# A change to a kernel

A Trainium2 kernel in raw Bass. Each change is traced through the code before it is run; then its result is given, and at the end why.

## The inputs

From the reference program:

~~~python
kernel_name = 'mk_flamingo_gated_d2_seqx_r4_ec4d10'
~~~

The reference program's inputs, by name, type and shape:

~~~text
x: float32 [4, 1024, 256]
ctx_1024: float32 [4, 77, 256]
mask_BxSxS2_bk0: bool [4, 1024, 77]
mask_1x1xSxS2_bk0: bool [1, 1, 1024, 77]
g_xattn: float32 [2]
g_ffn: float32 [2]
L0_xattn_Wq: float32 [256, 256]
L0_xattn_Wk: float32 [256, 256]
L0_xattn_Wv: float32 [256, 256]
L0_ffn_A: float32 [6, 100, 16]
L0_ffn_B: float32 [6, 16, 256]
L0_ffn_w_gate: float32 [256, 6]
L0_ffn_wt_w: float32 [256, 256]
L0_ffn_wt_b: float32 [256]
L0_ffn_wd_w: float32 [256, 256]
L0_ffn_wd_b: float32 [256]
L0_ffn_scale: float32 [1]
L1_xattn_Wv: float32 [16, 16]
L1_xattn_Wk: float32 [16, 16]
L1_xattn_Wq: float32 [16, 16]
L1_xattn_Wo: float32 [256, 256]
L1_xattn_bo: float32 [256]
L1_ffn_g_info: float32 [12, 2, 256]
L1_ffn_W_qkv: float32 [256, 768]
L1_ffn_W_proj: float32 [256, 256]
L1_ffn_b_proj: float32 [256]
~~~

## The kernel

This version passes the check below. Parts that the changes do not touch are left out, as marked.

~~~python
from contextlib import ExitStack
import numpy as np
import concourse.bass as bass
from concourse import mybir
F32 = mybir.dt.float32
BF16 = mybir.dt.bfloat16
U8 = mybir.dt.uint8
ALU = mybir.AluOpType
ACT = mybir.ActivationFunctionType
AX = mybir.AxisListType.X
B, S, C = 4, 1024, 256
KX = 77
# ... lines 13 to 15 left out
P = 128
# ... lines 17 to 20 left out
UNITS = B * 4
# ... lines 22 to 27 left out
def build_program(nc, ins, out):
    ctx = ExitStack()
    with ctx:
# ... lines 31 to 48 left out
        small = sb("small", [P, 544])
# ... lines 50 to 53 left out
        at = [0]
        def w(n):
            at[0] += n
            assert at[0] <= 4608
            return W[:, at[0] - n:at[0]]
# ... lines 59 to 108 left out
        mx0 = small[0:KX, 0:4]
        nb0 = small[0:KX, 4:8]
        den0 = small[0:KX, 8:12]
        rd0 = small[0:KX, 12:16]
        graw = small[:, 16:20]
# ... lines 114 to 130 left out
        gmx = small[:, 32:64]
        eq6 = small[:, 64:256].rearrange("p (i e) -> p i e", e=E)
        gm2 = small[:, 256:288]
        wtie = small[:, 288:294]
        amx = small[:, 296:328].rearrange("p (i o) -> p i o", o=1)
        asum = small[:, 328:360].rearrange("p (i o) -> p i o", o=1)
        arec = small[:, 360:392].rearrange("p (i o) -> p i o", o=1)
        fscale = small[:, 392:393]
# ... lines 139 to 184 left out
        Mn = small[:, 464:496].bitcast(BF16).rearrange("p (u q j) -> p u q j", u=2, q=8)
        rc1 = small[:, 528:544].rearrange("p (q j) -> p q j", q=4)
# ... lines 187 to 261 left out
        mro = XNf[0:16, 1024:1152].bitcast(BF16).rearrange("p (u n) -> p u n", u=2)
# ... lines 263 to 345 left out
        s_turn = sem("turn_filled")
        s_tfree = sem("pair_free")
        s_bfree = sem("small_turn_free")
# ... lines 349 to 366 left out
        def add_tiles(n):
            for a in left[:n]:
                PROLOGUE.append(("tile", a))
                if a == 15:
                    PROLOGUE.append(("rows", 0))
            del left[:n]
        for b in range(B):
# ... lines 374 to 380 left out
            PROLOGUE.append(("register sum", b))
            add_tiles(1)
        add_tiles(2)
        assert not left
        SHIFT = 2
        ORDER = [(n + SHIFT) % 16 for n in range(16)]
        PLAN = [[("tile", n)] for n in range(32)]
        PLAN[2].insert(0, ("rows", 1))
        PLAN[18].insert(0, ("rows", 0))
        PLAN_LAST = [[] for _ in range(32)]
        PLAN_LAST[2].append(("rows", 1))
        PAIRS0 = 33
        TURNS = sum(len(x) for x in PLAN)
        SMALL = [("rows", 1), ("rows", 0)]
        def small_turn(u, what, arg):
            return 2 * u + SMALL.index((what, arg))
        USERS = [("score", n) for n in range(4 * SHIFT)]
        for u in range(UNITS):
            last = u + 1 == UNITS
            for n, s in enumerate(ORDER):
                if s >= SHIFT or not last:
                    v = u if s >= SHIFT else u + 1
                    USERS += [("score", 64 * v + 4 * s + h) for h in range(4)]
                for what, arg in (PLAN_LAST if last else PLAN)[2 * n] + (PLAN_LAST if last else PLAN)[2 * n + 1]:
                    if what != "tile":
                        USERS.append(("small", small_turn(u, what, arg)))
        PLACE = {x: i for i, x in enumerate(USERS)}
        def third_bank(what, n):
            return bank(4 + PLACE[what, n] % 3)
# ... lines 410 to 416 left out
        def _(sp):
# ... lines 418 to 427 left out
            for i, n in enumerate(("g_xattn", "g_ffn")):
# ... lines 429 to 440 left out
            sp.dma_start(fscale, ins["scale"].rearrange("(a n) -> a n", a=1).to_broadcast([P, 1])).then_inc(s_wf, 16)
# ... lines 442 to 445 left out
            for i, n in enumerate(("wv1T", "wk1T", "wq1")):
# ... lines 447 to 454 left out
            for n, p in enumerate(K_ORDER):
# ... lines 456 to 461 left out
            def load_x_stack(u):
# ... lines 463 to 465 left out
                for n, p in enumerate(Q_ORDER):
# ... lines 467 to 484 left out
            def write_qk(dst, c, filled, written):
                rows = slice(C * (c // 2), C * (c // 2) + C)
                t = slice(512 * (c % 2), 512 * (c % 2) + 512)
                sp.wait_ge(filled, c + 1)
                for a in range(3):
                    sp.dma_start(dst[a, rows, t].rearrange("(j p) n -> p j n", p=P),
# ... lines 491 to 494 left out
            def load_parts(u, j):
                for dst, parts, order in ((QST[j], QP, Q_ORDER), (KST[j], KP, K_ORDER)):
                    for n, a in enumerate(order):
# ... lines 498 to 507 left out
            def load_max_parts(u, j):
                for n, a in enumerate(QM_ORDER):
# ... lines 510 to 514 left out
                for n, a in enumerate(KM_ORDER):
# ... lines 516 to 558 left out
            def store_row(j, half, filled, n, stored):
                sp.wait_ge(filled, n)
                sp.dma_start(MR[half], mro[:, half, :]).then_inc(s_mrw[half], 16)
# ... lines 562 to 570 left out
            def sort_out(u, half):
                b, rows, j = u // 4, 64 * (u % 2), u // 2 % 2
                sp.wait_ge(s_oe2, 2 * u + half + 2)
                for h in range(4):
                    v = slice(rows + 16 * h, rows + 16 * h + 16)
# ... lines 576 to 597 left out
            def body_sp(u, j, last=False, load=True):
                store_row(j, 1, s_bfree, small_turn(u, "rows", 1) + 1, u)
# ... lines 600 to 611 left out
                if not last:
                    store_row(1 - j, 0, s_bfree, small_turn(u, "rows", 0) + 1, u + 1)
# ... lines 614 to 624 left out
            for u in range(UNITS):
                body_sp(u, u % 2, last=u + 1 == UNITS, load=u + 2 < UNITS)
# ... lines 627 to 771 left out
        def _(act):
            act.wait_ge(s_g, 32)
            act.activation(gates[:, :], graw, ACT.Tanh).then_inc(s_gt, 1)
            for n, (dst, i, rows, cols) in enumerate(
# ... lines 776 to 778 left out
                act.copy(dst, bank(i)[0:rows, 0:cols]).then_inc(s_ksc, 1)
# ... lines 780 to 789 left out
            for b in range(B):
                act.wait_ge(s_nb0, 3 * b + 3)
                act.activation(P0[:, b, :], bank(4 + 2 * (b % 2), 2)[0:KX, :], ACT.Exp, bias=nb0[:, b:b + 1],
                               scale=1.0 / 16, accum_out=den0[:, b:b + 1]).then_inc(s_e0, 1)
# ... lines 794 to 824 left out
            for c in range(NC):
                act.wait_ge(s_dl, c + 1)
                act.activation(comb[:, 4 * c:4 * c + 4, :],
                               bank(2 * (c % 2), 2).rearrange("p (i n) -> p i n", i=4), ACT.Exp,
                               scale=fscale).then_inc(s_de, 1)
# ... lines 830 to 868 left out
            for m in range(2 * UNITS):
                if m >= 2:
                    act.wait_ge(s_pv, m - 1)
                for j in range(4):
                    n = 4 * m + j
                    if j == 2 and half_in(m) is not None:
                        part_h(half_in(m), bank(2))
                    act.wait_ge(s_sc, n + 1)
                    act.activation(P1[:, m % 2, j, :], score_bank1(n)[0:KX, :], ACT.Exp,
                                   scale=0.25).then_inc(s_e1, 1)
                if m >= 1:
                    copy_out1(m - 1)
                if m + 2 < 2 * UNITS:
                    stage_rows1(m + 2)
            copy_out1(2 * UNITS - 1)
            for c in range(NC):
                act.wait_ge(s_onT, c + 1)
                if c >= 2:
                    act.wait_ge(s_wo, c - 1)
                act.copy(OnT[:, c % 2], bank(2 * (c % 2), 2).rearrange("p (j t) -> p j t", j=2)).then_inc(s_onc, 1)
            def transpose_copy(c):
                act.wait_ge(s_tr, NC * 4 + c + 1)
                act.copy(XNT3[:, :, 512 * c:512 * c + 512],
                         bank(4, 2).rearrange("p (j t) -> p j t", j=2)).then_inc(s_xt, 1)
            def copy_sums(c):
                act.wait_ge(s_sim, c + 1)
                if c >= 1:
                    act.wait_ge(s_smt, c)
                act.copy(sums, bank(0)).then_inc(s_smc, 1)
            transpose_copy(0)
            for c in range(NC):
                q = q_pair(c).rearrange("p (j t) -> p j t", j=2)
                if c + 1 < NC:
                    transpose_copy(c + 1)
                act.wait_ge(s_qp, c + 1)
                if c >= 2:
                    act.wait_ge(s_qw[c % 2], 48 * (c // 2))
                act.copy(PB2[:, c % 2, 0], q).then_inc(s_qh, 1)
                if c >= 2:
                    act.wait_ge(s_sim, c - 1)
                act.wait_ge(s_qf, c + 1)
                act.activation(Qsq[:, c % 2], Qf[:, c % 2], ACT.Square).then_inc(s_qs, 1)
                if c >= 1:
                    copy_sums(c - 1)
                act.wait_ge(s_qr, c + 1)
                act.copy(PB2[:, c % 2, 1], resQ[:, c % 2]).then_inc(s_qm, 1)
            for c in range(NC):
                act.wait_ge(s_qp, NC + 2 * c + 1)
                if c >= 2:
                    act.wait_ge(s_kw2[c % 2], 48 * (c // 2))
                else:
                    act.wait_ge(s_qw[c % 2], 48 * (NC // 2))
                act.copy(PB2[:, c % 2, 0], k_pair(c).rearrange("p (j t) -> p j t", j=2)).then_inc(s_kh, 1)
                if c == 0:
                    copy_sums(NC - 1)
                act.wait_ge(s_krs, c + 1)
                act.copy(PB2[:, c % 2, 1], resK).then_inc(s_km, 1)
                if c == 1:
                    act.wait_ge(s_smk, 2 * NC)
                    act.activation(rn2, rn2, ACT.Sqrt).then_inc(s_rp, 1)
                    act.preload_act_table_set("natural_log_exp_and_others")
            for b in range(B):
                act.wait_ge(s_rm, 2 * b + 2)
                if b >= 1:
                    act.wait_ge(s_rpt, b)
                act.activation(Pn, bank(4, 2), ACT.Exp, bias=rnm[:, b:b + 1], scale=0.25,
                               accum_out=rden[:, b:b + 1]).then_inc(s_rex, 1)
                act.wait_ge(s_rpt, b + 1)
                if b >= 1:
                    act.wait_ge(s_rv, b)
                act.copy(PnT, bank(6, 2).rearrange("p (k n) -> p k n", k=TB)).then_inc(s_rpc, 1)
            act.wait_ge(s_rv, B)
            def exps(u, s, between=lambda: None):
                act.wait_ge(s_pv2, 16 * u + s + 1)
                for h in range(4):
                    n = 4 * s + h
                    if h == 3:
                        between()
                    act.wait_ge(s_sco, 64 * u + n + 1)
                    act.activation(PR[:, s % 2, h, :], third_bank("score", 64 * u + n), ACT.Exp,
                                   scale=0.25).then_inc(s_sfree, 1)
            def copy_out2(u, half):
                act.wait_ge(s_pv2, 16 * u + 8 * half + 10)
# ... lines 952 to 959 stand in the diff
                    if s >= SHIFT:
                        exps(u, s, between)
                    elif not last:
# ... lines 963 to 968 stand in the diff
            for u in range(UNITS):
                body_act(u, last=u + 1 == UNITS)
        @block.tensor
        def _(pe):
            def keep_warm(i, n):
                for _ in range(n):
                    pe.matmul(bank(i), identB[:, :], identB[:, :].unsqueeze(1).to_broadcast([P, 4, P]),
                              start=True, stop=True)
            pe.wait_ge(s_w0, 64)
            for j in range(2):
                for i in range(2):
                    mm = pe.matmul(bank(4 + j)[:, 0:308], wk0[:, i, P * j:P * j + P], ctxT[:, i, :],
                                   start=(i == 0), stop=(i == 1))
                mm.then_inc(s_ks, 1)
            pe.wait_ge(s_ksc, 2)
            for j in range(2):
                for i in range(2):
                    mm = pe.matmul(bank(6 + j)[:, 0:308], wq0[:, i, P * j:P * j + P], kT0[:, i, :],
                                   start=(i == 0), stop=(i == 1))
                mm.then_inc(s_ks, 1)
            for n in range(2):
                for b in (2 * n, 2 * n + 1):
                    for i in range(2):
                        mm = pe.matmul(bank(4 + n)[0:KX, C * (b % 2):C * (b % 2) + C],
                                       ctxT[:, i, KX * b:KX * b + KX], wv0[:, i, :],
                                       start=(i == 0 and b % 2 == 0), stop=(i == 1), skip_group_check=True)
                mm.then_inc(s_ks, 1)
            def ln_transposes(k, then=lambda c: None):
                pe.wait_ge(s_const, 8)
                for c in range(NC):
                    pe.wait_ge(s_xn, NC * k + c + 1)
                    if NC * k + c >= 2:
                        pe.wait_ge(s_xt, NC * k + c - 1)
                    for j in range(2):
                        for i in range(4):
                            mm = pe.transpose(bank(2 * (c % 2) + j)[:, P * i:P * i + P],
                                              ln_chunk_buf(c)[:, i, P * j:P * j + P], identF[:, :])
                    mm.then_inc(s_tr, 1)
                    then(c)
            def scores0(b):
                pe.wait_ge(s_xt, 2 * b + 2)
                if b < 2:
                    pe.wait_ge(s_ksc, 6)
                else:
                    pe.wait_ge(s_e0, b - 1)
                for q in range(2):
                    for i in range(2):
                        mm = pe.matmul(bank(4 + 2 * (b % 2) + q)[0:KX, :], KW0[:, i, KX * b:KX * b + KX],
                                       XNT[:, i, S * b + 512 * q:S * b + 512 * q + 512],
                                       start=(i == 0), stop=(i == 1))
                mm.then_inc(s_s0, 1)
            ln_transposes(0, lambda c: scores0(c // 2 - 1) if c in (3, 5) else None)
            for b in range(B):
                if 2 <= b + 1 < B:
                    scores0(b + 1)
                if b == 0:
                    pe.wait_ge(s_xt, NC)
                pe.wait_ge(s_v0, b + 1)
                for g in range(4):
                    n = 4 * b + g
                    if n >= 4:
                        pe.wait_ge(s_x1, n - 3)
                    for i in range(2):
                        q = P * (2 * g + i)
                        mm = pe.matmul(bank(g)[:, C * i:C * i + C], P0[:, b, q:q + P], V0s[:, b, :],
                                       start=(i == 0), stop=True, skip_group_check=True)
                    mm.then_inc(s_o0, 1)
            pe.wait_ge(s_wf, 16 * 9)
            pe.wait_ge(s_e0, B)
            for j in range(2):
                for i in range(2):
                    mm = pe.matmul(bank(4 + j)[:, 0:NB16], wtT[:, i, P * j:P * j + P], ballT[:, i, :],
                                   start=(i == 0), stop=(i == 1))
                mm.then_inc(s_ks, 1)
            pe.wait_ge(s_ksc, 8)
            for j in range(2):
                mm = pe.matmul(bank(6)[0:97, 0:C], BWt[:, j, :], wdT[:, j, :], start=(j == 0), stop=(j == 1))
            mm.then_inc(s_ks, 1)
            pe.wait_ge(s_x1, 4 * B)
            pe.wait_ge(s_ksc, 9)
# ... lines 1049 to 1388 left out
            def take_third(what, n):
                place = PLACE[what, n]
                if place >= 3:
                    before, i = USERS[place - 3]
                    pe.wait_ge(s_sfree if before == "score" else s_bfree, i + 1)
                return third_bank(what, n)
            def max_tile(p, a, j):
# ... lines 1396 to 1401 left out
                mm.then_inc(s_turn, 1)
            def max_rows(o, half):
                pe.transpose(o[0:16, 0:P], MX[:, half].rearrange("p j q -> p (j q)"), identF[:, :]).then_inc(s_turn, 1)
# ... lines 1405 to 1422 left out
            def body_pe(u, j, loads, last=False):
                jn = 1 - j
                p = PAIRS0 + 32 * u
                def turns(entries):
                    for what, arg in entries:
                        if what == "tile":
                            max_tile(p + arg, arg, jn)
                        else:
                            o = take_third("small", small_turn(u, what, arg))
                            pe.wait_ge(s_tfree, p + 16 * (1 - arg))
                            max_rows(o, arg)
                if not last:
                    pe.wait_ge(s_mst[jn], 16 * MSTACK_DMAS * loads)
                plan = PLAN_LAST if last else PLAN
                for n, s in enumerate(ORDER):
                    us, js = (u, j) if s >= SHIFT else (u + 1, jn)
                    if s < SHIFT and last:
# ... lines 1440 to 1456 left out
                    if last:
                        project2(n)
                if last:
                    values2(u, 15, j)
            def project2(i):
                c, q = i // 4, i % 4
                n = NC + c
                if i == 0:
                    pe.wait_ge(s_tfree, PAIRS0 + 32 * (UNITS - 1))
# ... lines 1466 to 1481 left out
            for what, arg in PROLOGUE:
                if what == "register scores":
                    register_scores(arg)
                elif what == "register transposes":
                    register_transposes(arg)
                elif what == "register values":
                    register_values(arg)
                elif what == "register sum":
                    register_sum(arg)
                else:
# ... lines 1492 to 1494 left out
                    if what == "tile":
                        max_tile(n, arg, 0)
                    else:
                        o = take_pair(n)
                        pe.wait_ge(s_tfree, n)
                        max_rows(o, arg)
# ... lines 1501 to 1512 left out
            for u in range(UNITS):
                body_pe(u, u % 2, (u + 1) // 2 + 1, last=u + 1 == UNITS)
# ... lines 1515 to 1517 left out
        def _(dve):
            def ln_stats(k, before):
                for b in range(B):
                    before(b)
# ... lines 1522 to 1531 left out
            def ln_chunks(k, chunks, then):
                for c in chunks:
                    dve.wait_ge(s_rs, 2 * (B * k + c // 2) + 2)
                    if NC * k + c >= 2:
                        before = (0, NC, 2 * NC, 4 * NC)[k]
                        dve.wait_ge(s_tr, before + (2 * (c - 1) if k == 2 and c >= 2 else c - 1))
# ... lines 1538 to 1761 left out
            def keep_sums(c):
                dve.wait_ge(s_smt, c + 1)
                for kind, dst in enumerate((rn2, dt2)):
# ... lines 1765 to 1840 left out
            def register_maximum(b):
                dve.wait_ge(s_rq, b + 1)
                dve.tensor_reduce(rmx[:, b:b + 1], bank(4, 2), AX, ALU.max).then_inc(s_rm, 1)
                dve.wait_ge(s_rm, 2 * b + 1)
                dve.tensor_scalar(rnm[:, b:b + 1], rmx[:, b:b + 1], -0.25, None, ALU.mult).then_inc(s_rm, 1)
            for c in range(NC):
                k = k_pair(c).rearrange("p (j t) -> p j t", j=2)
                dve.wait_ge(s_kh, c + 1)
                dve.tensor_copy(KT[:, :, 512 * c:512 * c + 512], k)
                if c >= 1:
                    dve.wait_ge(s_kl, c)
                else:
                    dve.wait_ge(s_sim, NC)
                dve.tensor_tensor(resK, k, PB2[:, c % 2, 0], ALU.subtract).then_inc(s_krs, 1)
                if c == NC - 1:
                    register_maximum(0)
                dve.wait_ge(s_qp, NC + 2 * c + 2)
                if c == 0:
                    dve.wait_ge(s_ql, NC)
                b, t = c // 2, 4 * (c % 2)
                for g in range(4):
                    vv = dve.tensor_copy(V2[:, 4 * b + g, t:t + 4, :],
                                         bank(6, 2).rearrange("p (i n) -> p i n", i=4)[:, :, 64 * g:64 * g + 64])
                vv.then_inc(s_vf, 1)
                class_chain(c)
                if c == 5:
                    register_operands()
            assert ch[0] == CLS_DONE
            def register_masked(b):
                dve.wait_ge(s_rex, b + 1)
                dve.reciprocal(rrd[:, b:b + 1], rden[:, b:b + 1]).then_inc(s_rc2, 1)
                dve.wait_ge(s_rc2, b + 1)
                dve.wait_ge(s_rv, b + 1)
                if b >= 1:
                    dve.wait_ge(s_rsm, b)
                for j in range(2):
                    v = slice(64 * j, 64 * j + 64)
                    dve.scalar_tensor_tensor(omk[v, j].rearrange("p (g d) -> p g d", g=8),
                                             bank(6)[v, 0:P].rearrange("p (g d) -> p g d", g=8), rrd[v, b:b + 1],
                                             rmask[v].unsqueeze(2).to_broadcast([64, 8, D]), ALU.mult,
                                             ALU.mult).then_inc(s_rk, 1)
            def register_kept(b):
                dve.wait_ge(s_rsm, b + 1)
                dve.tensor_scalar(regT[:, :, b, :], bank(7)[:, 0:2 * REG].rearrange("p (j r) -> p j r", j=2), 0.5,
                                  None, ALU.mult).then_inc(s_rgn, 1)
            def turn_wait(n):
                dve.wait_ge(s_turn, n + 1)
            def reduce_tile(n, p, a):
                half, q, h = a // 16, a // 4 % 4, a % 4
                turn_wait(n)
                dve.tensor_reduce(MX[:, half, h, q:q + 1], bank(2 * ((p + 1) % 2), 2), AX, ALU.max).then_inc(s_tfree, 1)
            def rows_turn(n, o, half, free):
                turn_wait(n)
                dve.tensor_scalar(mro[:, half, :], o[0:16, 0:P], -1.0, None, ALU.mult).then_inc(free, 1)
            def invert_sums(k, half):
                dve.wait_ge(s_dd2[half], 48 * k + 16)
                dve.reciprocal(Rd2[:, half, :], Rd2[:, half, :]).then_inc(s_rc2, 1)
            n = 0
            for what, arg in PROLOGUE:
                if what == "register scores":
                    register_maximum(arg)
                elif what == "register values":
                    register_masked(arg)
                elif what == "register sum":
                    register_kept(arg)
                elif what == "tile":
                    reduce_tile(n, n, arg)
                    n += 1
                elif what == "rows":
                    dve.wait_ge(s_rq, B)
                    rows_turn(n, bank(2 * ((n + 1) % 2)), arg, s_tfree)
                    n += 1
            for i in range(LEAD):
                reduce_tile(n + i, n + i, 32 - LEAD + i)
            def body_dve(u, last=False):
                n = PAIRS0 + TURNS * u
                for what, arg in sum(PLAN_LAST if last else PLAN, []):
                    if what == "tile":
                        if arg == 24 and u >= 2 and u % 2 == 0:
                            for half in range(2):
# ... lines 1921 to 1927 stand in the diff
                    o = OT2[:, j, batches, 0:REG]
                    dve.scalar_tensor_tensor(o, o, 0.5, regT[:, j, batches, :], ALU.mult, ALU.add).then_inc(s_avg, 1)
            def x4_chunk(c):
                dve.wait_ge(s_wo, NC + c + 1)
                dve.wait_ge(s_xb, B + c // 2 + 1)
                xs = X[:, 4 * c:4 * c + 4, :]
                dve.scalar_tensor_tensor(xs, bank(2 * (c % 2), 2).rearrange("p (i n) -> p i n", i=4),
                                         gates[:, 3:4], xs, ALU.mult, ALU.add).then_inc(s_x3, 1)
            for u in range(UNITS):
                if u + 1 == UNITS:
                    dve.wait_ge(s_nd2, 4 * (B - 1))
                    average_registers(slice(0, B - 1))
                body_dve(u, last=u + 1 == UNITS)
            x4_chunk(0)
            invert_sums(UNITS // 2 - 1, 0)
            for c in range(1, 3):
                x4_chunk(c)
            dve.wait_ge(s_nd2, UNITS - 1)
            average_registers(slice(B - 1, B))
            for c in range(3, 5):
                x4_chunk(c)
            invert_sums(UNITS // 2 - 1, 1)
            for c in range(5, NC):
                x4_chunk(c)
def kernel(**inputs):
    import numpy as _np
    import concourse.bacc as _bacc
    from concourse import mybir as _mybir
    from concourse.bass_utils import run_bass_kernel_spmd as _run
    i = {k: _np.asarray(v) for k, v in inputs.items()}
    lay = {
        "x": i["x"],
        "ctxT": i["ctx_1024"].transpose(2, 0, 1).reshape(C, B * KX),
        "wk0T": i["L0_xattn_Wk"].T,
        "wq0": i["L0_xattn_Wq"],
        "wv0T": i["L0_xattn_Wv"].T,
        "mask0T": i["mask_BxSxS2_bk0"].transpose(0, 2, 1),
        "mask1T": i["mask_1x1xSxS2_bk0"][0, 0].T,
        "g_xattn": i["g_xattn"],
        "g_ffn": i["g_ffn"],
        "w_gate": i["L0_ffn_w_gate"],
        "ballT": i["L0_ffn_B"].transpose(2, 0, 1).reshape(C, E * R),
        "AT": i["L0_ffn_A"].transpose(0, 2, 1).reshape(E * R, L),
        "A1": i["L0_ffn_A"].transpose(1, 0, 2).reshape(L, E * R),
        "wtT": i["L0_ffn_wt_w"].T,
        "wt_b": i["L0_ffn_wt_b"],
        "wdT": i["L0_ffn_wd_w"].T,
        "wd_b": i["L0_ffn_wd_b"],
        "scale": i["L0_ffn_scale"],
        "wv1T": i["L1_xattn_Wv"].T,
        "wk1T": i["L1_xattn_Wk"].T,
        "wq1": i["L1_xattn_Wq"],
        "wo1T": i["L1_xattn_Wo"].T,
        "bo1": i["L1_xattn_bo"],
        "g_info": i["L1_ffn_g_info"],
        "wqkv": i["L1_ffn_W_qkv"],
        "wproj": i["L1_ffn_W_proj"],
        "bproj": i["L1_ffn_b_proj"],
    }
    nc = _bacc.Bacc("TRN2", target_bir_lowering=False, num_devices=1)
    arrays, args = {}, {}
    for name, a in lay.items():
        a = _np.ascontiguousarray(a)
        arrays[f"in_{name}"] = a
        args[name] = nc.dram_tensor(f"in_{name}", a.shape, _mybir.dt.from_np(a.dtype), kind="ExternalInput").ap()
    out = nc.dram_tensor("out_0", (B, S, C), F32, kind="ExternalOutput").ap()
    build_program(nc, args, out)
    r = _run(nc, [arrays], core_ids=[0])
    return r.results[0]["out_0"]
~~~

## The check

Each version is built for the chip and then run in the instruction-level simulator with its race detector on. The run must end, and the outputs must be finite and agree with the reference within bounds. A version can fail by a data race, a semaphore race, a deadlock, NaN or inf, wrong values, a read of memory that it has not written, or a refusal by the build. The simulator fills memory that was never written with NaN and refuses most reads of bytes that still belong to an earlier tile. The race detector takes semaphore waits and drains, with what follows from them, as order. Queue order serves between TensorE's matmuls and transposes, except in the row-tile case below; on another engine it does not order a compute instruction's write after an earlier compute instruction's read, whatever the distance. It also counts as data races, when nothing orders them, two engines on one PSUM bank and 32-partition quadrant, reads included; two matmuls from different row tiles of one tiling mode into one bank and quadrant; and two Pool instructions in which different Q7 cores both read or both write the same 16 partitions, the cores being counted from each operand's start partition. A wait on an engine's compute instruction covers its earlier compute instructions. Most reads of SBUF or PSUM bytes last written under another tensor's name are refused, padding included.

## Change 1, to the kernel above

~~~diff
--- before.py
+++ after.py
@@ -952,8 +952,13 @@
                 if u >= 1:
                     act.wait_ge(s_od2[half], 80 * u)
                 act.copy(Oe2[:, half, :], bank(7)).then_inc(s_oe2, 1)
+            def copy_rows(u, half, step):
+                before = sum(len(x) for x in PLAN[:2 * step])
+                act.wait_ge(s_turn, PAIRS0 + TURNS * u + before + 1)
+                act.activation(mro[:, half, :], third_bank("small", small_turn(u, "rows", half))[0:16, 0:P], ACT.Copy,
+                               scale=-1.0).then_inc(s_bfree, 1)
             def body_act(u, last=False):
-                for s in ORDER:
+                for step, s in enumerate(ORDER):
                     def between():
                         if s in (0, 8):
                             copy_out2(u, int(s == 0))
@@ -963,6 +968,9 @@
                         exps(u + 1, s, between)
                     else:
                         between()
+                    for half, at in ((1, 1), (0, 9)):
+                        if step == at and not (last and half == 0):
+                            copy_rows(u, half, step)
             act.sem_inc(s_oe2, 1)
             for s in range(SHIFT):
                 exps(0, s)
@@ -1921,7 +1929,7 @@
                                 invert_sums((u - 2) // 2, half)
                         reduce_tile(n, PAIRS0 + 32 * u + arg, arg)
                     else:
-                        rows_turn(n, third_bank("small", small_turn(u, what, arg)), arg, s_bfree)
+                        assert what == "rows"
                     n += 1
             def average_registers(batches):
                 for j in range(2):
~~~

### Trace

1. Hunks.
   - ACT gains `copy_rows(u, half, step)`. It computes `before` from `PLAN`, waits on `s_turn`, reads `third_bank("small", ...)[0:16, 0:P]` (one of banks 4 to 6), writes `mro[:, half, :]` and increments `s_bfree`.
   - `for s in ORDER` becomes `for step, s in enumerate(ORDER)`.
   - After each step's exps, half 1 is copied at step 1 and half 0 at step 9. The latter is skipped in the last unit.
   - DVE's `rows_turn(...)` in `body_dve` becomes an assert, with `n += 1` kept. Its `turn_wait(n)` and its `s_bfree` increment go.

2. Constants. `PLAN` has 32 tiles plus rows 1 at the head of `PLAN[2]` and rows 0 at the head of `PLAN[18]`, so `TURNS` = 34. `PAIRS0` = 33. `UNITS` = 16. `PLAN_LAST` holds one entry in all: `PLAN_LAST[2]` = [rows 1].

3. Are the turn numbers right at u = 0? Step 1 gives `sum(len(x) for x in PLAN[:2])` = 2, so the wait is 33 + 0 + 2 + 1 = 36. DVE formerly reached rows 1 with n = 35 after tiles 0 and 1 and waited for 36. These agree. Step 9 sums `PLAN[:18]` = 18 + 1 = 19, giving a wait of 53. DVE's n there was 33 + 19 = 52, with a wait of 53. These agree as well.

4. Middle unit, u = 7: base 33 + 238 = 271. The waits are 274 and 291, and the old DVE waits were the same. Each wait names the transpose that fills the bank being read.

5. Operands: ScalarE may read PSUM and write SBUF. The 16 partitions and 128 columns match both sides, and Copy with an immediate scale of -1 equals the old multiply. The loop variable `at` is local to `body_act`, so the list used by `w` is untouched.

6. Is `s_bfree` met by two producers? Prologue rows pass `s_tfree`, and `body_dve` no longer increments `s_bfree`. Only ACT increments it on the printed lines, rows 1 before rows 0, as `SMALL` numbers them. The next tenant of the bank waits through `take_third` for i + 1, which covers this read.

7. Could removal of the DVE turn expose `MX`? Rows 1 transposes half 1 at turn 35 of unit 0. DVE next writes half 1 with tile 16, whose own `turn_wait` is for a later PE turn and so covers the transpose. Half 0 is next written by the following unit's tile 0, again after a later turn.

8. Could ACT overwrite `mro` while a row store still reads it? ACT waits for the same PE completion value that DVE used before its write, so the ordering inherited through PE is carried to ACT in units 0 to 14. The full chain through the stack loads lies in lines left out.

9. Can PE need ACT's later work before it issues the rows turn? In `USERS` the small turn follows the step's four scores, and ACT has freed those before `copy_rows`. PE also waits for `s_tfree`, which DVE supplies from max tiles. The next score that reuses the small bank is the third of the next step, while ACT has no work of that step before the copy. No cycle appears in a normal unit.

10. Last unit, u = 15: is `before` still right? ACT calls `copy_rows(15, 1, 1)`, since only half 0 is excluded. It sums `PLAN[:2]` = 2 although PE takes `plan = PLAN_LAST if last else PLAN`. The wait is 33 + 34·15 + 2 + 1 = 546. Before unit 15, PE has made 33 + 510 = 543 turns. Its only planned entry then is rows 1, whose `max_rows` increment makes 544. The old DVE path used n = 543 and waited for 544, confirming that count.

11. Can two more `s_turn` increments arrive? `PLAN_LAST` has no tiles and no rows 0. The printed projection consumer waits on `s_wo`, not `s_turn`. Some of `project2` is left out, but no printed line gives a further turn. ACT stops at 546 with the semaphore at 544.

12. Consequence: `s_bfree` stays at `small_turn(15, "rows", 1)` = 30, while SP's `store_row` in unit 15 waits for 31. ACT never reaches the exps for its remaining steps, so `s_sfree` stops too, and PE's later `take_third` calls cannot all pass. None of these can raise `s_turn`.

13. Weighing: units 0 to 14 have matching turn counts and no race on the printed lines. The last unit's off-by-two wait is independent of timing, so the forecast is a hang at ACT's step 1 of unit 15.

Verdict before the run: it deadlocks (chance of passing: 3 in 100).

### Result

The version deadlocked.

~~~text
DeadlockException: Deadlock detected!
simulate(): machine quiescent with 42 timeline(s) still parked — deadlock:
  core 0 I-1362: parked on SemWait { wait: SyncWait { sync_type: semaphore, id: 241, ant_name: Some("small_turn_free"), wait_mode: sem_ge_imm, wait_value: Some(31), wait_reg: None }, receive_overhead_ns: 0 }
  core 0 I-16395: parked on SemWait { wait: SyncWait { sync_type: semaphore, id: 241, ant_name: Some("small_turn_free"), wait_mode: sem_ge_imm, wait_value: Some(31), wait_reg: None }, receive_overhead_ns: 29 }
  core 0 I-1882: parked on SemWait { wait: SyncWait { sync_type: semaphore, id: 248, ant_name: Some("out2_factors_moved0"), wait_mode: sem_ge_imm, wait_value: Some(336), wait_reg: None }, receive_overhead_ns: 35 }
~~~

## Trying a fix

Step 10 found it: in unit 15 `before` counts `PLAN`, so ACT awaits 546 turns where PE makes 544. Hence both `small_turn_free` waits for 31 stay parked, as step 12 says; `out2_factors_moved0` at 336 is likely downstream. The repair must count `PLAN_LAST` there.

~~~diff
--- before.py
+++ after.py
@@ -954,5 +954,5 @@
                 act.copy(Oe2[:, half, :], bank(7)).then_inc(s_oe2, 1)
             def copy_rows(u, half, step):
-                before = sum(len(x) for x in PLAN[:2 * step])
+                before = sum(len(x) for x in (PLAN_LAST if u + 1 == UNITS else PLAN)[:2 * step])
                 act.wait_ge(s_turn, PAIRS0 + TURNS * u + before + 1)
                 act.activation(mro[:, half, :], third_bank("small", small_turn(u, "rows", half))[0:16, 0:P], ACT.Copy,
~~~

In unit 15 `PLAN_LAST[:2]` is empty, so ACT waits for 33 + 510 + 0 + 1 = 544, the turn that PE's last `max_rows` makes; `s_bfree` then reaches 31. Units 0 to 14 keep their counts. The remaining risk is a race on `mro` against a row store whose ordering lies partly in left-out lines, which the deadlock could have hidden. ACT takes its order from the same PE turn as DVE did, so that risk looks small. Chance of passing: 86 in 100.

The patched version passed the check.

The run confirms that a wait for 544 in unit 15 ends the deadlock, and that the other counts and the order on `mro` stand under the checker; the patched version was not run on a chip. The patch cures the count and gives up nothing: ACT still copies the rows in all units. That the `out2_factors_moved0` wait lay downstream was a guess at left-out lines, though no wait stays parked now. Of the two waits for 31, step 12 gives that value only for SP's in `store_row`; the other fits PE's `take_third` for the third score after the small turn, but the message names no engine. `PLAN_LAST[:2]` is not itself empty: it holds two empty lists, so the sum is 0.

## Why change 1 failed

The deciding rule comes from the code: a wait must not exceed the increments that its producer makes, counted over the list that the producer takes, `PLAN_LAST` in the last unit. Before the change, DVE's `n` advanced over that same list in `body_dve`, so `rows_turn` waited for the right turn. A chip would hang too (not run): the Trainium skill's "Debugging Trainium Hangs" lists unsatisfiable semaphore waits as a cause.

The trace in hindsight. The forecast was right. Step 10 decided it, and step 12 followed the stall to the value in the message. Steps 6, 8 and 11 leaned partly on left-out lines: other producers of `s_bfree`, the ordering of `mro` against its stores, and turns inside `project2`. The patched version differs only in the count and passes, so under the checker no race on `mro` or on the small bank remains, and no cycle in units 0 to 14.

To carry over. When a running counter becomes a closed formula, as here where the consumer moved to another engine, recount the wait in every iteration whose schedule differs, such as the last, using the list that the producer takes there.
